# A change to a kernel

A Trainium2 kernel in raw Bass. Each change is traced through the code before it is run; then its result is given, and at the end why.

## The inputs

From the reference program:

~~~python
kernel_name = 'mk_flamingo_gated_d2_seqx_r4_350b77'
~~~

The reference program's inputs, by name, type and shape:

~~~text
x: float32 [8, 112, 256]
ctx_1024: float32 [8, 375, 256]
g_xattn: float32 [2]
g_ffn: float32 [2]
L0_xattn_gamma_x: float32 [256]
L0_xattn_beta_x: float32 [256]
L0_xattn_gamma_l: float32 [256]
L0_xattn_beta_l: float32 [256]
L0_xattn_Wq: float32 [256, 512]
L0_xattn_Wkv: float32 [256, 1024]
L0_xattn_Wo: float32 [512, 256]
L0_ffn_gate_w: float32 [256, 8]
L0_ffn_bias: float32 [8]
L0_ffn_up_w: float32 [8, 256, 1024]
L0_ffn_up_b: float32 [8, 1024]
L0_ffn_down_w: float32 [8, 1024, 256]
L0_ffn_down_b: float32 [8, 256]
L0_ffn_sw_up: float32 [256, 1024]
L0_ffn_sb_up: float32 [1024]
L0_ffn_sw_down: float32 [1024, 256]
L0_ffn_sb_down: float32 [256]
L1_xattn_Wq: float32 [256, 256]
L1_xattn_bq: float32 [256]
L1_xattn_Wk: float32 [256, 256]
L1_xattn_bk: float32 [256]
L1_xattn_Wv: float32 [256, 256]
L1_xattn_bv: float32 [256]
L1_xattn_Wo: float32 [256, 256]
L1_xattn_bo: float32 [256]
L1_ffn_sim_matrix: float32 [256, 16]
L1_ffn_gates: float32 [16]
L1_ffn_q_proj: float32 [16, 256, 64]
L1_ffn_k_proj: float32 [16, 256, 64]
L1_ffn_v_proj: float32 [16, 256, 64]
L1_ffn_o_proj: float32 [16, 64, 256]
~~~

## The kernel

This version passes the check below. Parts that the changes do not touch are left out, as marked.

~~~python
from contextlib import ExitStack
import numpy as np
# ... lines 3 to 8 stand in the diff
P = 128
B, TQ, D = 8, 112, 256
TK = 375
TOK = B * TQ
NT = TOK // P
KC = D // P
CR = TK // 3
H0, DH0 = 8, 64
NK0 = TK + TQ
KP0 = 122
NKP0 = 4 * KP0
E0, FF = 8, 1024
FM = FF // P
H1, DH1 = 16, 16
E1, DH2 = 16, 64
EPS = 1e-5
def positive(v):
    return not isinstance(v, int) or v > 0
def hold(eng, waits_seen):
    eng.sem_inc(waits_seen, 1)
def build(nc, a, out):
    ctx = ExitStack()
    with ctx:
        def sb(name, shape, dt=F32):
            return ctx.enter_context(nc.sbuf_tensor(name, shape, dt))
        def sem(name):
            return ctx.enter_context(nc.semaphore(name))
        ps = ctx.enter_context(nc.psum_tensor("ps", [P, 8, 512], F32))
# ... lines 37 to 46 left out
        x = sb("x", [P, NT, D])
        xn = sb("xn", [P, NT, D])
        xnT = sb("xnT", [P, KC, TOK])
        OT = sb("OT", [P, 4, TOK])
        gate = sb("gate", [P, 4])
        tgate = sb("tgate", [P, 4])
        affine = sb("affine", [P, 4, KC])
        st6 = sb("st6", [P, NT, 6])
        mv = sb("mv", [P, NT, 2])
        veps = sb("veps", [P, NT])
        rstd = sb("rstd", [P, NT])
        negmax = sb("negmax", [P, 4])
# ... lines 59 to 65 stand in the diff
        wexp = sb("wexp", [P, E0, NT])
        wtok = sb("wtok", [P, NT, E0 + 1])
        wT = sb("wT", [E0 + 1, TOK])
        gw = sb("gw", [P, KC, E0])
        gbias = sb("gbias", [P, E0])
        upb_rows = sb("upb_rows", [(E0 + 1) * FM, P])
        upb = sb("upb", [P, (E0 + 1) * FM])
        dnb = sb("dnb", [E0 + 1, D])
        w1 = sb("w1", [P, 4, KC, D])
        b1 = sb("b1", [P, 2, KC])
        bv = sb("bv", [P, D])
        bo = sb("bo", [P, D])
        simm = sb("simm", [P, KC, E1])
        simsq = sb("simsq", [P, KC, E1])
# ... lines 80 to 87 stand in the diff
                n = int(np.prod(shape[1:]))
                names = " ".join("abcd"[:len(shape) - 1])
                v = arena[0:shape[0], at:at + n].rearrange(
                    f"p ({names}) -> p {names}", **dict(zip("abcd", shape[1:])))
                views.append(v)
                at += n
            assert at <= ARENA, at
            return views
        (wq, wkv, wo, cx_0, cx_1, hat_0, hat_1, kvin_0, kvin_1, kaug_0, kaug_1, v_0, v_1, qa_0, qa_1, probs, pT,
         ) = layout(0, [P, KC, H0, P], [P, KC, 1024], [P, 4, D], [CR, 3, D], [CR, 3, D],
                    [CR, 3, D], [CR, 3, D], [P, KC, NKP0], [P, KC, NKP0], [P, H0, NKP0], [P, H0, NKP0],
# ... lines 99 to 108 stand in the diff
                    [TQ, 4, TK], [CR, 2, 3 * TQ])
# ... lines 110 to 129 stand in the diff
        s_fill = sem("constants_made")
        s_seen = sem("waits_seen")
        s_tanh = sem("gates_tanh")
        s_stat, s_rstd, s_xn = sem("stats_done"), sem("rstd_done"), sem("xn_done")
        s_xt, s_xte = sem("xn_transposed"), sem("xnT_ready")
        s_op = sem("outproj_done")
        s_cst, s_cstat, s_crstd, s_hat, s_lat = (sem(n) for n in (
            "ctx_partial_stats", "ctx_stats", "ctx_rstd", "ctx_normed", "latents_in"))
        s_link_v, s_link_p, s_link_a = sem("vector_chain"), sem("pool_chain"), sem("scalar_chain")
        def ring(tag):
            return {n: sem(f"{tag}_{n}") for n in (
                "t1", "q", "k", "v", "t1e", "qe", "ke", "ve", "s", "max", "exp", "rinv",
                "norm", "pt", "pte", "pv", "ote")}
        L0, L1 = ring("l0"), ring("l1")
        s_qt = sem("l1_q_biased")
        s_rlog = sem("router_logits")
# ... lines 146 to 152 stand in the diff
            "squares_ready", "gating_products", "gating_norms", "gating_z", "gating_exp", "gating_ready"))
        s_gsum = sem("gating_sums")
        s_sge, s_sgz = sem("gates_exp"), sem("gates_loaded")
        (s_xb, s_m, s_mx, s_qkv, s_qk, s_qkTe, s_sc, s_scm, s_nm, s_ex, s_ri, s_p2, s_p2e, s_o, s_att, s_mixd, s_mt,
         s_mte) = (sem("f_" + n) for n in (
             "xb", "qkv_products", "mix_step", "qkv_ready", "qk_transposed", "qkT_ready", "scores", "masked", "max",
             "exp", "rinv", "p_transposed", "pT_ready", "o", "att", "mixed", "mix_transposed", "mixT_ready"))
        s_mixg = sem("f_group_used")
        s_out, s_y = sem("out_stored"), sem("y_ready")
        block = ctx.enter_context(nc.Block())
        @block.sync
        def _(sp):
            def ctx_load(n, dst, p):
                sp.dma_start(dst[p], a["ctx"][n, :, :].rearrange("(p t) d -> p t d", t=3)).then_inc(s_cx[p], 16)
            sp.dma_start(x[:, :, :], a["x"].rearrange("b q d -> (b q) d").rearrange("(t p) d -> p t d", p=P)).then_inc(s_x, 16)
            ctx_load(0, cx, 0)
            sp.dma_start(ident[:, :], a["ident"]).then_inc(s_const, 16)
            sp.dma_start(affine[:, :, :].rearrange("p a c -> p (a c)"), a["affine"]).then_inc(s_const, 16)
            sp.dma_start(qsign[:, :], a["qsign"]).then_inc(s_const, 16)
            sp.dma_start(wq, a["wq"].rearrange("(c p) h m -> p c h m", p=P)).then_inc(s_w0, 16)
            sp.dma_start(cos_t[:, :], a["cos"]).then_inc(s_const, 16)
            sp.dma_start(sin_t[:, :], a["sin"]).then_inc(s_const, 16)
            sp.dma_start(wkv, a["wkv"].rearrange("(c p) n -> p c n", p=P)).then_inc(s_w0, 16)
            ctx_load(1, cx, 1)
            sp.dma_start(wo, a["wo"].rearrange("(c p) n -> p c n", p=P)).then_inc(s_w0, 16)
            small = [
# ... lines 179 to 181 left out
                (gbias[:, :], a["rbias"].rearrange("(a n) -> a n", a=1).broadcast_to([P, E0])),
                (upb_rows[0:FM, :], a["sb_up"].rearrange("(m p) -> m p", p=P)),
                (upb_rows[FM:, :], a["up_b"].rearrange("e (m p) -> (e m) p", p=P)),
                (dnb[0:E0, :], a["down_b"]),
                (dnb[E0:E0 + 1, :], a["sb_down"].rearrange("(a n) -> a n", a=1)),
                (b1[:, :, :].rearrange("p a c -> p (a c)"), a["bqk"]),
                (bv[:, :], a["bv"].rearrange("(a n) -> a n", a=1).broadcast_to([P, D])),
                (bo[:, :], a["bo"].rearrange("(a n) -> a n", a=1).broadcast_to([P, D])),
                (simm[:, :, :], a["sim"].rearrange("(c p) e -> p c e", p=P)),
                (gates[:, :], a["gates"].rearrange("(a n) -> a n", a=1).broadcast_to([P, E1])),
            ]
# ... lines 193 to 216 stand in the diff
                for p in (0, 1):
                    sp.wait_ge(L1["t1"], (i * 2 + p + 1) * KC)
                    ctx_load(i * 2 + p + 2, cy, p)
            for t in range(NT):
                sp.wait_ge(s_y, t + 1)
                sp.dma_start(out.rearrange("b q d -> (b q) d")[t * P:(t + 1) * P, :], x[:, t, :]).then_inc(s_out, 16)
            sp.wait_ge(s_out, 16 * NT)
        @block.gpsimd
        def _(pool):
# ... lines 226 to 231 left out
            pool.memset(wtok[:, :, E0:E0 + 1], 1.0).then_inc(s_fill, 1)
# ... lines 233 to 238 left out
            def tile_rstd(k):
                pool.wait_ge(s_stat, k + 1)
                link(pool.tensor_scalar(veps[:, :], mv[:, :, 1], EPS, None, ALU.add))
                pool.tensor_tensor(rstd[:, :], veps[:, :], mhalf[:, 0:NT], ALU.pow).then_inc(s_rstd, 1)
            def ctx_norm(n, p, late=False):
                pool.wait_ge(s_cstat, n + 1)
                hold(pool, s_seen)
                pool.tensor_scalar(vepsc[:, :], mvc[:, :, 1], EPS, None, ALU.add).then_inc(s_crstd, 1)
                pool.wait_ge(s_crstd, 2 * n + 1)
                pool.tensor_tensor(rstdc[:, :], vepsc[:, :], mhalf[0:CR, 0:3], ALU.pow).then_inc(s_crstd, 1)
# ... lines 249 to 252 left out
                for t in range(3):
                    ins = pool.tensor_scalar(hat[p][:, t, :], cx[p][:, t, :], mvc[:, t, 0:1], rstdc[:, t:t + 1],
                                             ALU.subtract, ALU.mult)
                ins.then_inc(s_hat, 1)
            def latents(n, p):
                if positive(n - 1):
                    pool.wait_ge(L0["v"], (n - 1) * 4)
                pool.tensor_copy(kvin[p][:, :, TK:NK0], xnT[:, :, bass.ds(n * TQ, TQ)]).then_inc(s_lat, 1)
            ctx_norm(0, 0)
            tile_rstd(0)
            tile_rstd(1)
            pool.wait_ge(s_xte, NT)
            latents(0, 0)
            ctx_norm(1, 1)
            latents(1, 1)
            with pool.Fori(0, 3) as i:
                for p in (0, 1):
# ... lines 270 to 278 stand in the diff
            def f_rows(n, p):
                if positive(n - 1):
                    pool.wait_ge(s_m, (n - 1) * 8)
                pool.tensor_copy(xb[p], xnT[:, :, bass.ds(n * TQ, TQ)]).then_inc(s_xb, 1)
            f_rows(0, 0)
            f_rows(1, 1)
            with pool.Fori(0, 3) as i:
                f_rows(i * 2 + 2, 0)
                f_rows(i * 2 + 3, 1)
        @block.scalar
        def _(act):
            def xnT_out(k, scale, bias):
                for t in range(NT):
                    act.wait_ge(s_xt, k * NT + t + 1)
                    for c in range(KC):
                        src = ps[:, t, c * P:(c + 1) * P]
                        dst = xnT[:, c, t * P:(t + 1) * P]
                        if scale is None:
                            ins = act.activation(dst, src, ACT.Copy)
                        else:
                            ins = act.activation(dst, src, ACT.Identity, scale=affine[:, scale, c:c + 1],
                                                 bias=affine[:, bias, c:c + 1])
                    ins.then_inc(s_xte, 1)
            act.wait_ge(s_const, 16 * N_CONST)
            def l0_t1(n, p):
                for c in range(KC):
# ... lines 305 to 307 left out
                    act.activation(kvin[p][:, c, 0:TK], ps[:, 5 + c, 0:TK], ACT.Identity,
                                   scale=affine[:, 0, c:c + 1], bias=affine[:, 1, c:c + 1]).then_inc(L0["t1e"], 1)
            def l0_q(n, p):
                for k in range(2):
# ... lines 312 to 315 left out
                    act.activation(qaug[p][:, 4 * k:4 * k + 4, :].rearrange("p h q -> p (h q)"),
                                   ps[:, bank, 0:4 * TQ], ACT.Copy, scale=qsign[:, 0:1]).then_inc(L0["qe"], 1)
            def l0_v(n, p, j):
# ... lines 319 to 321 left out
                act.activation(v0[p][:, j, :], ps[0:KP0, L0_BANK["v", j], :], ACT.Copy).then_inc(L0["ve"], 1)
            def l0_exp(n, h):
# ... lines 324 to 327 left out
                act.activation(probs[:, h % 4, 0:NK0], ps[0:TQ, h % 2, 0:NK0], ACT.Exp, bias=negmax[0:TQ, h % 2:h % 2 + 1],
                               accum_out=rsum[0:TQ, h % 4:h % 4 + 1]).then_inc(L0["exp"], 1)
            def l0_pt(g, h):
# ... lines 331 to 333 left out
                act.activation(pT[:, h % 2, :], ps[0:KP0, 2 + h % 2, 0:4 * TQ], ACT.Copy).then_inc(L0["pte"], 1)
            def l0_ot(n):
                act.wait_ge(L0["pv"], (n + 1) * H0)
                act.activation(OT[:, :, bass.ds(n * TQ, TQ)], ps[:, 4, 0:4 * TQ].rearrange("p (c q) -> p c q", c=4),
                               ACT.Copy).then_inc(L0["ote"], 1)
            def l0_batch(n, p, nxt):
                for h in range(H0):
                    l0_exp(n, h)
                    if nxt:
# ... lines 343 to 358 left out
            with act.Fori(0, 3) as i:
                l0_batch(i * 2 + 1, 1, True)
                l0_batch(i * 2 + 2, 0, True)
            l0_batch(7, 1, False)
            l0_pt(8 * H0 - 2, 6)
            l0_pt(8 * H0 - 1, 7)
            l0_ot(7)
            act.wait_ge(s_small, 16 * N_SMALL)
            act.activation(tgate[:, :], gate[:, :], ACT.Tanh).then_inc(s_tanh, 1)
            act.activation(sgate[:, :], gates[:, :], ACT.Exp, scale=-1.0).then_inc(s_sge, 1)
# ... lines 369 to 391 stand in the diff
            xnT_out(2, None, None)
            def l1_t1(n, p):
                for c in range(KC):
                    act.wait_ge(L1["t1"], n * KC + c + 1)
                    if c == 0 and positive(n - 1):
                        act.wait_ge(L1["v"], (n - 1) * 3)
                    act.activation(ctxT[p][:, c, :], ps[:, 5 + c, 0:TK], ACT.Copy).then_inc(L1["t1e"], 1)
            def l1_k(n, p):
                for c in range(KC):
# ... lines 401 to 403 left out
                    act.activation(kT[p][:, c, :], ps[:, (6, 7)[c], 0:TK], ACT.Identity,
                                   bias=b1[:, 1, c:c + 1]).then_inc(L1["ke"], 1)
            def l1_exp(n, h):
# ... lines 407 to 410 left out
                act.activation(probs1[:, h % 4, :], ps[0:TQ, h % 2, 0:TK], ACT.Exp, bias=negmax[0:TQ, h % 2:h % 2 + 1],
                               accum_out=rsum[0:TQ, h % 4:h % 4 + 1]).then_inc(L1["exp"], 1)
            def l1_pt(g, h):
# ... lines 414 to 416 left out
                act.activation(pT1[:, h % 2, :], ps[0:CR, 2 + h % 2, 0:3 * TQ], ACT.Copy).then_inc(L1["pte"], 1)
            def l1_ot(n):
                act.wait_ge(L1["pv"], (n + 1) * H1)
                act.activation(OT[:, 0:KC, bass.ds(n * TQ, TQ)], ps[:, 4, 0:KC * TQ].rearrange("p (c q) -> p c q", c=KC),
                               ACT.Copy).then_inc(L1["ote"], 1)
            def l1_batch(n, p, nxt):
                for h in range(H1):
                    l1_exp(n, h)
                    if nxt and h == 2:
                        l1_t1(n + 1, 1 - p)
                    if nxt and h == 6:
# ... lines 428 to 435 left out
            with act.Fori(0, 3) as i:
# ... lines 437 to 443 left out
            act.wait_ge(s_xte, 4 * NT)
            act.activation(xsq, xnT[:, :, :], ACT.Square).then_inc(s_gsq, 1)
# ... lines 446 to 448 left out
            def f_att(n, p, step):
                if step == 1:
                    act.wait_ge(s_qk, n + 1)
                    act.activation(qkT, ps[0:DH2, 4, 0:2 * TQ].rearrange("p (a q) -> p a q", a=2), ACT.Copy)\
                       .then_inc(s_qkTe, 1)
                if step == 2:
                    act.wait_ge(s_nm, n + 1)
                    act.activation(pr2, scm, ACT.Exp, bias=am[:, 0:1], accum_out=am[:, 1:2]).then_inc(s_ex, 1)
                if step == 4:
                    act.wait_ge(s_p2, n + 1)
                    act.activation(pT2, ps[0:TQ, 6, 0:TQ], ACT.Copy).then_inc(s_p2e, 1)
                if step == 7:
                    act.wait_ge(s_mt, n + 1)
                    act.activation(mixT[:, :, bass.ds(n * TQ, TQ)].rearrange("p (a k) q -> p a k q", a=2),
                                   ps[:, 4:6, 0:4 * TQ].rearrange("p a (k q) -> p a k q", k=4), ACT.Copy)\
                       .then_inc(s_mte, 1)
            with act.Fori(0, 8) as n:
# ... lines 466 to 468 left out
        def _(dve):
# ... lines 470 to 474 left out
            def ctx_stats(n, p):
                dve.wait_ge(s_cx[p], (n // 2 + 1) * 16 if isinstance(n, int) else n * 8 + (8 if p else 16))
                if positive(n):
                    dve.wait_ge(s_hat, n)
                for t in range(3):
                    ins = dve.bn_stats(st6c[:, t, :], cx[p][:, t, :])
# ... lines 481 to 483 left out
                for t in range(3):
                    ins = dve.bn_aggr(mvc[:, t, :], st6c[:, t, :])
# ... lines 486 to 493 left out
            def tile_norm(k, src, last=True):
                dve.wait_ge(s_rstd, k + 1)
                dve.wait_ge(s_stat, k + 1)
                for t in range(NT):
                    ins = dve.tensor_scalar(xn[:, t, :], src[:, t, :], mv[:, t, 0:1], rstd[:, t:t + 1],
                                            ALU.subtract, ALU.mult)
# ... lines 500 to 503 left out
            def residual(k, g, bias):
                dve.wait_ge(s_tanh, 1)
                for t in range(NT):
                    dve.wait_ge(s_op, k * NT + t + 1)
                    src = ps[:, t, 0:D]
                    if bias is not None:
                        link(dve.tensor_tensor(xn[:, t, :], src, bias[:, :], ALU.add))
                        src = xn[:, t, :]
                    ins = dve.scalar_tensor_tensor(x[:, t, :], src, tgate[:, g:g + 1], x[:, t, :], ALU.mult, ALU.add)
# ... lines 513 to 522 left out
            def l0_k(n, p, m):
# ... lines 524 to 527 left out
                for half in (0, 1):
                    src = ps[64 * half:64 * half + 64, bank, 0:NK0]
                    h = 2 * m + half
                    dve.tensor_tensor(kaug[p][0:64, h, 0:NK0], src, cos_t[64 * half:64 * half + 64, :], ALU.mult)
                    ins = dve.tensor_tensor(kaug[p][64:128, h, 0:NK0], src, sin_t[64 * half:64 * half + 64, :], ALU.mult)
# ... lines 533 to 537 left out
            def softmax_norm(L, g, h, buf, n):
# ... lines 539 to 542 left out
                dve.tensor_scalar(buf[:, r, 0:n], buf[:, r, 0:n], rinv[0:TQ, r:r + 1], None, ALU.mult)\
                   .then_inc(L["norm"], 1)
            def l0_batch(n, p, nxt, stats):
                for h in range(H0):
                    softmax_max(L0, n * H0 + h, h, NK0)
                    if nxt and h >= 4:
# ... lines 549 to 556 left out
            with dve.Fori(0, 2) as i:
# ... lines 558 to 561 left out
            l0_batch(7, 1, False, False)
            softmax_norm(L0, 8 * H0 - 1, 7, probs, NKP0)
            residual(0, 0, None)
            tile_stats(x)
            tile_norm(2, x)
            def bc(v, n):
                return v.unsqueeze(2).broadcast_to([v.shape[0], v.shape[1], n])
            def bcm(v, m):
# ... lines 570 to 575 stand in the diff
            dve.wait_ge(s_rexp, 1)
            link(dve.tensor_scalar(rt[:, 2, :], rt[:, 1, :], 1.0, None, ALU.add))
            link(dve.reciprocal(rt[:, 3, :], rt[:, 2, :]))
            def first_largest(view, m, oh, work, iota_v, top, val, idx):
                link(dve.tensor_reduce(top, view, AX, ALU.max))
                link(dve.tensor_tensor(work, view, bc(top, m), ALU.is_lt))
                link(dve.tensor_scalar(work, work, 1000.0, None, ALU.mult))
                link(dve.tensor_tensor(work, work, iota_v, ALU.add))
                link(dve.tensor_reduce(idx, work, AX, ALU.min))
                link(dve.tensor_tensor(oh, work, bc(idx, m), ALU.is_equal))
            io8 = bcm(iota[:, 0:E0], NT)
            first_largest(rv(3), E0, rv(4), rv(5), io8, rs1[:, 0, :], None, rs1[:, 1, :])
            link(dve.scalar_tensor_tensor(rt[:, 6, :], rt[:, 4, :], -4.0, rt[:, 3, :], ALU.mult, ALU.add))
            first_largest(rv(6), E0, rv(7), rv(8), io8, rs1[:, 2, :], None, rs1[:, 3, :])
            link(dve.tensor_tensor(rs1[:, 4, :], rs1[:, 0, :], rs1[:, 2, :], ALU.add))
            link(dve.tensor_scalar(rs1[:, 4, :], rs1[:, 4, :], 1e-6, None, ALU.add))
            link(dve.reciprocal(rs1[:, 5, :], rs1[:, 4, :]))
            link(dve.tensor_tensor(rt[:, 9, :], rt[:, 4, :], rt[:, 7, :], ALU.add))
            link(dve.tensor_tensor(rt[:, 10, :], rt[:, 9, :], rt[:, 3, :], ALU.mult))
            dve.tensor_tensor(wtok[:, :, 0:E0], rv(10), bc(rs1[:, 5, :], E0), ALU.mult).then_inc(s_route, 1)
            dve.tensor_tensor(wexp[:, :, :].rearrange("p e t -> p t e"), rv(10), bc(rs1[:, 5, :], E0), ALU.mult)\
# ... lines 597 to 612 stand in the diff
                ins = dve.tensor_tensor(acc[:, t, :], acc[:, t, :], down_src(t), ALU.add)
            link(ins)
            link(dve.tensor_scalar(acc[:, :, :], acc[:, :, :], 0.1, None, ALU.mult))
            link(dve.tensor_reduce(rs1[:, 0, :], acc[:, :, :], AX, ALU.max, apply_absolute_value=True))
            link(dve.tensor_scalar(rs1[:, 1, :], rs1[:, 0, :], 1e-6, None, ALU.add))
            link(dve.reciprocal(rs1[:, 2, :], rs1[:, 1, :]))
            link(dve.tensor_tensor(acc[:, :, :], acc[:, :, :], bc(rs1[:, 2, :], D), ALU.mult))
            link(dve.scalar_tensor_tensor(x[:, :, :], acc[:, :, :], tgate[:, 2:3], x[:, :, :], ALU.mult, ALU.add))
            tile_stats(x)
            tile_norm(3, x)
            def l1_q(n, p):
                for c in range(KC):
# ... lines 625 to 627 left out
                    dve.tensor_scalar(qt[:, c, :], ps[:, (7, 5)[c], 0:TQ], b1[:, 0, c:c + 1], 0.25,
                                      ALU.add, ALU.mult).then_inc(s_qt, 1)
                for c in range(KC):
# ... lines 631 to 633 left out
                    dve.tensor_tensor(qm[p][:, 8 * c:8 * c + 8, :], bcm(qt[:, c, :], 8), bc(headmask[:, :], TQ),
                                      ALU.mult).then_inc(L1["qe"], 1)
            def l1_v(n, p, j):
# ... lines 637 to 639 left out
                src = ps[0:CR, (5, 6, 7)[j], 0:D].rearrange("p (g o d) -> p g o d", o=2, d=DH1)
                bias = bv[0:CR, :].rearrange("p (g o d) -> p g o d", o=2, d=DH1)
                dst = vm[p][:, j].rearrange("p (g o) d -> p g o d", o=2)
                for o in (0, 1):
                    ins = dve.tensor_tensor(dst[:, :, o, 16 * o:16 * o + 16], src[:, :, o, :], bias[:, :, o, :], ALU.add)
                ins.then_inc(L1["ve"], 1)
            def l1_batch(n, p, nxt):
                for h in range(H1):
                    softmax_max(L1, n * H1 + h, h, TK)
                    if nxt and h == 4:
                        l1_q(n + 1, 1 - p)
                    if nxt and h in (8, 10, 12):
# ... lines 652 to 659 left out
            with dve.Fori(0, 3) as i:
# ... lines 661 to 668 left out
            link(dve.tensor_copy(n2[:, 0:B], ps[0:TQ, 1, 0:B]))
            dve.tensor_copy(n2[:, B:], ps[0:TQ, 2, 0:E1]).then_inc(s_gsum, 1)
            dve.wait_ge(s_sge, 1)
            link(dve.tensor_scalar(sgate[:, :], sgate[:, :], 1.0, None, ALU.add))
            link(dve.reciprocal(gates[:, :], sgate[:, :]))
            dve.wait_ge(s_gpow, 1)
            link(dve.tensor_scalar(n2[:, :], rn2[:, :], 1e-12, None, ALU.max))
            link(dve.reciprocal(rn2[:, :], n2[:, :]))
            def gv(k):
                return g1[:, k, :].rearrange("p (b e) -> p b e", b=B)
            link(dve.tensor_tensor(gv(0), ps[0:TQ, 0, 0:B * E1].rearrange("p (b e) -> p b e", b=B),
                                   bc(rn2[:, 0:B], E1), ALU.mult))
            link(dve.tensor_tensor(gv(0), gv(0), bcm(rn2[:, B:], B), ALU.mult))
            link(dve.tensor_tensor(gv(0), gv(0), bcm(gates[0:TQ, :], B), ALU.subtract))
            io16 = bcm(iota[0:TQ, :], B)
            first_largest(gv(0), E1, gv(4), gv(5), io16, gs[:, 0, :], None, gs[:, 1, :])
            link(dve.scalar_tensor_tensor(g1[:, 6, :], g1[:, 4, :], -8.0, g1[:, 0, :], ALU.mult, ALU.add))
            first_largest(gv(6), E1, gv(7), gv(8), io16, gs[:, 2, :], None, gs[:, 3, :])
            link(dve.tensor_tensor(g1[:, 9, :], g1[:, 4, :], g1[:, 7, :], ALU.add))
            link(dve.tensor_scalar(gs[:, 4, :], gs[:, 0, :], 0.0, None, ALU.is_le))
            link(dve.tensor_tensor(gv(9), gv(9), bc(gs[:, 4, :], E1), ALU.mult))
            link(dve.tensor_scalar(g1[:, 10, :], g1[:, 0, :], 0.0, None, ALU.is_gt))
            link(dve.tensor_tensor(g1[:, 9, :], g1[:, 9, :], g1[:, 10, :], ALU.add))
            link(dve.tensor_scalar(g1[:, 11, :], g1[:, 0, :], 0.0, None, ALU.max))
            link(dve.tensor_scalar(gs[:, 5, :], gs[:, 0, :], 0.0, None, ALU.max))
            dve.tensor_tensor(gv(1), gv(11), bc(gs[:, 5, :], E1), ALU.subtract).then_inc(s_gz, 1)
            dve.wait_ge(s_gexp, 1)
            link(dve.tensor_tensor(g1[:, 3, :], g1[:, 2, :], g1[:, 9, :], ALU.mult))
            link(dve.tensor_reduce(gs[:, 1, :], gv(3), AX, ALU.add))
            link(dve.reciprocal(gs[:, 2, :], gs[:, 1, :]))
            link(dve.tensor_tensor(rw[:, :, :], gv(3), bc(gs[:, 2, :], E1), ALU.mult))
            def rwe(n, e):
                return rw[:, bass.ds(n, 1), e:e + 1].rearrange("p a b -> p (a b)")
            def f_mix(n, p, g):
# ... lines 703 to 705 left out
                for o, m in ((0, mix0), (1, mix1)):
                    src = ps[0:TQ, g % 4, o * 192:o * 192 + 192]
                    if g == 0:
# ... lines 709 to 711 left out
                        ins = dve.tensor_scalar(m, src, rwe(n, o), None, ALU.mult)
                    else:
                        ins = dve.scalar_tensor_tensor(m, src, rwe(n, 2 * g + o), m, ALU.mult, ALU.add)
                ins.then_inc(s_mx, 1)
                if g == 7:
                    dve.wait_ge(s_mx, n * 8 + 8)
                    dve.tensor_tensor(qkv[:, p, :], mix0, mix1, ALU.add).then_inc(s_qkv, 1)
            def f_att(n, p, step):
                if step == 2:
                    dve.wait_ge(s_sc, n + 1)
                    dve.scalar_tensor_tensor(scm, ps[0:TQ, 5, 0:TQ], 0.125, causal[:, :], ALU.mult, ALU.add)\
                       .then_inc(s_scm, 1)
                    dve.wait_ge(s_scm, n + 1)
                    dve.tensor_reduce(am[:, 0:1], scm, AX, ALU.max, negate=True).then_inc(s_nm, 1)
                if step == 3:
                    dve.wait_ge(s_ex, n + 1)
                    dve.reciprocal(am[:, 2:3], am[:, 1:2]).then_inc(s_ri, 1)
                if step == 5:
                    dve.wait_ge(s_o, n + 1)
                    dve.wait_ge(s_ri, n + 1)
                    dve.tensor_scalar(att, ps[0:TQ, 7, 0:DH2], am[:, 2:3], None, ALU.mult).then_inc(s_att, 1)
                    dve.wait_ge(s_att, n + 1)
                    dve.tensor_tensor(mixed, bcm(att, E1),
                                      bc(rw[:, bass.ds(n, 1), :].rearrange("p a e -> p (a e)"), DH2), ALU.mult)\
# ... lines 736 to 741 left out
            with dve.Fori(0, 3) as i:
# ... lines 743 to 749 left out
            for t in range(NT):
                dve.wait_ge(s_op, 2 * NT + t + 1)
                dve.scalar_tensor_tensor(x[:, t, :], ps[:, t, 0:D], tgate[:, 3:4], x[:, t, :], ALU.mult, ALU.add)\
                   .then_inc(s_y, 1)
        @block.tensor
        def _(pe):
            def T(dst, src, k):
                return pe.transpose(dst, src, ident[0:k, 0:k])
# ... lines 758 to 764 left out
            def l0_t1(n, p):
                pe.wait_ge(s_hat, n + 1)
                for c in range(KC):
                    l0_bank_free(n, "t1", c)
                    for t in range(3):
                        ins = T(ps[:, 5 + c, t * CR:(t + 1) * CR], hat[p][:, t, c * P:(c + 1) * P], CR)
# ... lines 771 to 826 left out
            def l0_batch(n, p, nxt):
                for h in range(H0):
                    l0_s(n, p, h)
                    if nxt:
# ... lines 831 to 840 left out
                    elif positive(n):
# ... lines 842 to 845 left out
            pe.wait_ge(s_xte, NT)
# ... lines 847 to 851 left out
            with pe.Fori(0, 3) as i:
# ... lines 853 to 860 left out
            def out_proj(wt, src, chunks, start_bank=0):
                for t in range(NT):
                    for c in range(chunks):
                        ins = pe.matmul(ps[:, t, 0:D], src[:, c, t * P:(t + 1) * P], wt[:, c, :],
                                        start=(c == 0), stop=(c == chunks - 1))
                    ins.then_inc(s_op, 1)
            pe.wait_ge(L0["ote"], B)
            pe.wait_ge(L0["pte"], B * H0)
            pe.wait_ge(L0["ke"], B * 4)
            out_proj(wo, OT, 4)
            pe.wait_ge(s_small, 16 * N_SMALL)
            T(ps[:, 7, 0:(E0 + 1) * FM], upb_rows[:, :], (E0 + 1) * FM).then_inc(s_upbt, 1)
            xn_T(1, 1)
            pe.wait_ge(s_upbe, 1)
            pe.wait_ge(s_xte, 2 * NT)
            for t in range(NT):
                for c in range(KC):
# ... lines 878 to 920 stand in the diff
            pe.wait_ge(s_route, 2)
            for t in range(NT):
                ins = T(ps[0:E0 + 1, t // 4, (t % 4) * P:(t % 4 + 1) * P], wtok[:, t, :], P)
            ins.then_inc(s_wt, 1)
            pe.wait_ge(s_wte, 1)
            pe.wait_ge(s_acc, (E0 + 1) * NT)
            for t in range(NT):
                ins = pe.matmul(ps[:, 4 + t // 2, (t % 2) * D:(t % 2) * D + D], wT[:, t * P:(t + 1) * P], dnb[:, :],
# ... lines 929 to 931 left out
            pe.wait_ge(s_xte, 3 * NT)
            def l1_t1(n, p):
                pe.wait_ge(s_cx[p], (n // 2 + 5) * 16 if isinstance(n, int) else n * 8 + (8 if p else 16) + 64)
                if positive(n):
                    pe.wait_ge(L1["ve"], n * 3)
                for c in range(KC):
                    for t in range(3):
                        ins = T(ps[:, 5 + c, t * CR:(t + 1) * CR], cy[p][:, t, c * P:(c + 1) * P], CR)
                    ins.then_inc(L1["t1"], 1)
            def l1_q(n, p):
                for k in range(KC):
# ... lines 943 to 948 left out
                    for c in range(KC):
                        ins = pe.matmul(ps[:, bank, 0:TQ], w1[:, 0, c, k * P:(k + 1) * P],
                                        xnT[:, c, bass.ds(n * TQ, TQ)], start=(c == 0), stop=(c == KC - 1))
# ... lines 952 to 960 left out
            def l1_v(n, p, j):
# ... lines 962 to 965 left out
                for c in range(KC):
                    ins = pe.matmul(ps[0:CR, (5, 6, 7)[j], 0:D], ctxT[p][:, c, j * CR:(j + 1) * CR], w1[:, 2, c, :],
# ... lines 968 to 978 left out
            def l1_pt(g, h):
# ... lines 980 to 982 left out
                for j in range(3):
                    ins = T(ps[0:CR, 2 + h % 2, j * TQ:(j + 1) * TQ], probs1[:, h % 4, j * CR:(j + 1) * CR], TQ)
                ins.then_inc(L1["pt"], 1)
            def l1_pv(g, h, n, p):
# ... lines 987 to 991 left out
                pair = h // 2
                r, col = 32 * (pair % 4), (pair // 4) * TQ
# ... lines 994 to 997 left out
            def l1_batch(n, p, nxt):
                for h in range(H1):
                    l1_s(n, p, h)
                    if nxt:
# ... lines 1002 to 1013 left out
                    elif positive(n):
# ... lines 1015 to 1022 left out
            with pe.Fori(0, 3) as i:
# ... lines 1024 to 1031 left out
            pe.wait_ge(L1["ote"], B)
            out_proj(w1[:, 3], OT, KC)
            xn_T(3, 3)
            pe.wait_ge(s_xte, 4 * NT)
            pe.wait_ge(s_gsq, 2)
            for b in range(B):
                for c in range(KC):
                    pe.matmul(ps[0:TQ, 0, b * E1:(b + 1) * E1], xnT[:, c, b * TQ:(b + 1) * TQ], simm[:, c, :],
# ... lines 1040 to 1043 left out
            for c in range(KC):
                ins = pe.matmul(ps[0:TQ, 2, 0:E1], ones[:, 0:TQ], simsq[:, c, :], start=(c == 0), stop=(c == KC - 1))
            ins.then_inc(s_gmm, 1)
            pe.wait_ge(s_wF, 32)
            def f_qkv(n, p, g):
                if g == 0:
                    pe.wait_ge(s_xb, n + 1)
                    if isinstance(n, int) and n == 0:
# ... lines 1052 to 1087 left out
            with pe.Fori(0, 3) as i:
# ... lines 1089 to 1095 left out
            pe.wait_ge(s_mte, B)
            pe.wait_ge(s_mx, 64)
            pe.wait_ge(s_att, B)
# ... lines 1099 to 1105 left out
def constants():
    c = {"ident": np.eye(P, dtype=np.float32)}
    inv = (1.0 / np.float32(10000.0) ** (np.arange(0, DH0, 2, dtype=np.float32) / np.float32(DH0))).astype(np.float32)
    pos = (3 * np.arange(CR)[None, :] + np.arange(3)[:, None]).reshape(-1).astype(np.float32)
# ... lines 1110 to 1119 left out
def kernel(**inputs):
# ... lines 1121 to 1125 left out
    wq = i["L0_xattn_Wq"].reshape(D, H0, DH0)
    arrays = {
# ... lines 1128 to 1131 left out
        "gate_w": i["L0_ffn_gate_w"], "rbias": i["L0_ffn_bias"], "up_w": i["L0_ffn_up_w"], "up_b": i["L0_ffn_up_b"],
# ... lines 1133 to 1149 left out
~~~

## The check

Each version is built for the chip and then run in the instruction-level simulator with its race detector on. The run must end, and the outputs must be finite and agree with the reference within bounds. A version can fail by a data race, a semaphore race, a deadlock, NaN or inf, wrong values, a read of memory that it has not written, or a refusal by the build. The simulator fills memory that was never written with NaN and refuses most reads of bytes that still belong to an earlier tile. The race detector takes semaphore waits and drains, with what follows from them, as order. Queue order serves between TensorE's matmuls and transposes, except in the row-tile case below; on another engine it does not order a compute instruction's write after an earlier compute instruction's read, whatever the distance. It also counts as data races, when nothing orders them, two engines on one PSUM bank and 32-partition quadrant, reads included; two matmuls from different row tiles of one tiling mode into one bank and quadrant; and two Pool instructions in which different Q7 cores both read or both write the same 16 partitions, the cores being counted from each operand's start partition. A wait on an engine's compute instruction covers its earlier compute instructions. Most reads of SBUF or PSUM bytes last written under another tensor's name are refused, padding included.

## Change 1, to the kernel above

~~~diff
--- before.py
+++ after.py
@@ -3,6 +3,7 @@
 import concourse.bass as bass
 from concourse import mybir
 F32 = mybir.dt.float32
+F32R = mybir.dt.float32r
 ALU = mybir.AluOpType
 ACT = mybir.ActivationFunctionType
 AX = mybir.AxisListType.X
@@ -59,7 +60,7 @@
         rsum = sb("rsum", [P, 4])
         rinv = sb("rinv", [P, 4])
         wbuf0 = sb("wbuf0", [P, 2 * FM * D])
-        hbuf = sb("hbuf", [P, 4, TOK])
+        hbuf = sb("hbuf", [P, 2, TOK])
         acc = sb("acc", [P, NT, D])
         rt = sb("rt", [P, 14, NT * E0])
         rs1 = sb("rs1", [P, 6, NT])
@@ -80,8 +81,25 @@
         gates = sb("gates", [P, E1])
         sgate = sb("sgate", [P, E1])
         rw = sb("rw", [TQ, B, E1])
-        ARENA = 26700
-        arena = sb("arena", [P, ARENA])
+        st6c = sb("st6c", [CR, 3, 6])
+        mvc = sb("mvc", [CR, 3, 2])
+        vepsc = sb("vepsc", [CR, 3])
+        rstdc = sb("rstdc", [CR, 3])
+        n2 = sb("n2", [TQ, B + E1])
+        rn2 = sb("rn2", [TQ, B + E1])
+        gs = sb("gs", [TQ, 6, B])
+        am = sb("am", [TQ, 4])
+        ARENA = 27200
+        with nc.sbuf_tensor("arena", [P, ARENA], F32) as arena:
+            pass
+        spare = ExitStack()
+        def split_buf(name, shape):
+            return spare.enter_context(nc.sbuf_tensor(name, shape, F32R))
+        w_hi = [split_buf(f"w_hi{k}", [P, 2 * FM * D]) for k in (0, 1)]
+        w_lo = [split_buf(f"w_lo{k}", [P, 2 * FM * D]) for k in (0, 1)]
+        x_hi, x_lo = split_buf("x_hi", [P, KC, TOK]), split_buf("x_lo", [P, KC, TOK])
+        h_hi, h_lo = split_buf("h_hi", [P, 4, TOK]), split_buf("h_lo", [P, 4, TOK])
+        spare.close()
         def layout(start, *shapes):
             views, at = [], start
             for shape in shapes:
@@ -99,10 +117,6 @@
                     [KP0, 4, 512], [KP0, 4, 512], [P, H0, TQ], [P, H0, TQ], [TQ, 4, NKP0], [KP0, 2, 4 * TQ])
         cx, hat, kvin, kaug = (cx_0, cx_1), (hat_0, hat_1), (kvin_0, kvin_1), (kaug_0, kaug_1)
         v0, qaug = (v_0, v_1), (qa_0, qa_1)
-        st6c = sb("st6c", [CR, 3, 6])
-        mvc = sb("mvc", [CR, 3, 2])
-        vepsc = sb("vepsc", [CR, 3])
-        rstdc = sb("rstdc", [CR, 3])
         (cy_0, cy_1, ctxT_0, ctxT_1, kT_0, kT_1, vm_0, vm_1, qt, qm_0, qm_1, probs1, pT1,
          ) = layout(0, [CR, 3, D], [CR, 3, D], [P, KC, TK], [P, KC, TK], [P, KC, TK], [P, KC, TK],
                     [CR, 3, H1, 32], [CR, 3, H1, 32], [P, KC, TQ], [P, H1, TQ], [P, H1, TQ],
@@ -110,20 +124,14 @@
         cy, ctxT, kT = (cy_0, cy_1), (ctxT_0, ctxT_1), (kT_0, kT_1)
         vm, qm = (vm_0, vm_1), (qm_0, qm_1)
         (wqkv, wo1) = layout(ARENA - 6144 - 2048, [P, KC, E1, 3 * DH2], [P, E1 * DH2 // P, D])
-        (wbuf1,) = layout(ARENA - 4096, [P, 2 * FM * D])
         (mixT, xsq, xb_0, xb_1, qkv, mix0, mix1, qkT, scm, pr2, pT2, att, mixed, g1,
          ) = layout(0, [P, 8, TOK], [P, KC, TOK], [P, KC, TQ], [P, KC, TQ], [TQ, 2, 192], [TQ, 192], [TQ, 192],
                     [DH2, 2, TQ], [TQ, TQ], [TQ, TQ], [TQ, TQ], [TQ, DH2], [TQ, E1, DH2], [TQ, 16, B * E1])
         xb = (xb_0, xb_1)
-        n2 = sb("n2", [TQ, B + E1])
-        rn2 = sb("rn2", [TQ, B + E1])
-        gs = sb("gs", [TQ, 6, B])
-        am = sb("am", [TQ, 4])
-        wbuf = (wbuf0[:, :], wbuf1)
-        def w_up(k):
-            return wbuf[k][:, 0:FM * D].rearrange("p (c n) -> p c n", c=KC)
-        def w_down(k):
-            return wbuf[k][:, FM * D:2 * FM * D].rearrange("p (m n) -> p m n", m=FM)
+        def w_up(w):
+            return w[:, 0:FM * D].rearrange("p (c n) -> p c n", c=KC)
+        def w_down(w):
+            return w[:, FM * D:2 * FM * D].rearrange("p (m n) -> p m n", m=FM)
         s_const, s_x, s_w0, s_small, s_w1, s_wF = (sem(n) for n in (
             "consts_loaded", "x_loaded", "w_l0_loaded", "small_loaded", "w_l1_loaded", "w_l1ffn_loaded"))
         s_cx = [sem("ctx_loaded_even"), sem("ctx_loaded_odd")]
@@ -146,7 +154,10 @@
         s_rexp, s_rz = sem("router_exp"), sem("router_z")
         s_route = sem("router_weights")
         s_upbt, s_upbe = sem("upb_transposed"), sem("upb_ready")
-        s_wl = [sem("expert_w_even"), sem("expert_w_odd")]
+        s_wl = sem("expert_w_loaded")
+        s_whi, s_wsplit = sem("expert_w_high"), sem("expert_w_split")
+        s_xhi, s_xsplit = sem("x_high"), sem("x_split")
+        s_hhi, s_hsplit = sem("h_high"), sem("h_split")
         s_up, s_gelu, s_down, s_acc = (sem(n) for n in ("up_done", "gelu_done", "down_done", "acc_done"))
         s_wt, s_wte, s_bias = sem("wT_done"), sem("wT_ready"), sem("bias_mm_done")
         s_gsq, s_gmm, s_gpow, s_gz, s_gexp, s_grw = (sem(n) for n in (
@@ -193,24 +204,21 @@
             for dst, src in small:
                 sp.dma_start(dst, src).then_inc(s_small, 16)
             assert len(small) == N_SMALL
-            sp.dma_start(w_up(0), a["sw_up"].rearrange("(c p) n -> p c n", p=P)).then_inc(s_wl[0], 16)
-            sp.dma_start(w_down(0), a["sw_down"].rearrange("(m p) n -> p m n", p=P)).then_inc(s_wl[0], 16)
+            sp.dma_start(w_up(wbuf0), a["sw_up"].rearrange("(c p) n -> p c n", p=P)).then_inc(s_wl, 16)
+            sp.dma_start(w_down(wbuf0), a["sw_down"].rearrange("(m p) n -> p m n", p=P)).then_inc(s_wl, 16)
             for k, name in enumerate(("w1q", "w1k", "w1v", "w1o")):
                 sp.dma_start(w1[:, k], a[name].rearrange("(c p) n -> p c n", p=P)).then_inc(s_w1, 16)
             with sp.Fori(0, 3) as i:
                 for p in (0, 1):
                     sp.wait_ge(s_hat, i * 2 + p + 1)
                     ctx_load(i * 2 + p + 2, cx, p)
-            sp.wait_ge(s_op, NT)
-            with sp.Fori(0, 4) as i:
-                for p in (1, 0):
-                    e = i * 2 + (1 - p)
-                    sp.wait_ge(s_down, e * FM + 1)
-                    sp.dma_start(w_up(p), a["up_w"][e, :, :].rearrange("(c p) n -> p c n", p=P)).then_inc(s_wl[p], 16)
-                    sp.dma_start(w_down(p), a["down_w"][e, :, :].rearrange("(m p) n -> p m n", p=P)).then_inc(s_wl[p], 16)
+            with sp.Fori(0, E0) as e:
+                sp.wait_ge(s_wsplit, e * 8 + 8)
+                sp.dma_start(w_up(wbuf0), a["up_w"][e, :, :].rearrange("(c p) n -> p c n", p=P)).then_inc(s_wl, 16)
+                sp.dma_start(w_down(wbuf0), a["down_w"][e, :, :].rearrange("(m p) n -> p m n", p=P)).then_inc(s_wl, 16)
+            sp.wait_ge(s_down, (E0 + 1) * FM)
             ctx_load(0, cy, 0)
             ctx_load(1, cy, 1)
-            sp.wait_ge(s_down, E0 * FM)
             sp.dma_start(wqkv, a["wqkv"].rearrange("(c p) e n -> p c e n", p=P)).then_inc(s_wF, 16)
             sp.dma_start(wo1, a["o_proj"].rearrange("(k p) n -> p k n", p=P)).then_inc(s_wF, 16)
             with sp.Fori(0, 3) as i:
@@ -270,9 +278,9 @@
                     ctx_norm(i * 2 + p + 2, p)
                     latents(i * 2 + p + 2, p)
             tile_rstd(2)
+            tile_rstd(3)
             pool.memset(vm_0[:, :, :, :], 0.0).then_inc(s_fill, 1)
             pool.memset(vm_1[:, :, :, :], 0.0).then_inc(s_fill, 1)
-            tile_rstd(3)
             tile_rstd(4)
             pool.wait_ge(s_gsum, 1)
             pool.tensor_tensor(rn2[:, :], n2[:, :], phalf[0:TQ, 0:B + E1], ALU.pow).then_inc(s_gpow, 1)
@@ -369,23 +377,46 @@
             act.wait_ge(s_upbt, 1)
             act.activation(upb[:, :], ps[:, 7, 0:(E0 + 1) * FM], ACT.Copy).then_inc(s_upbe, 1)
             xnT_out(1, None, None)
+            for j in range(8):
+                c = slice(512 * j, 512 * (j + 1))
+                act.wait_ge(s_wl, 32)
+                act.activation(w_hi[0][:, c], wbuf0[:, c], ACT.Copy).then_inc(s_whi, 1)
+            act.wait_ge(s_xte, 2 * NT)
+            act.activation(x_hi[:, :, :], xnT[:, :, :], ACT.Copy).then_inc(s_xhi, 1)
             act.wait_ge(s_rz, 1)
             act.activation(rt[:, 1, :], rt[:, 0, :], ACT.Exp, scale=-1.0).then_inc(s_rexp, 1)
             act.wait_ge(s_upbe, 1)
-            def gelu(o, m, row):
+            def split_w(o, k, j):
+                if j == 0:
+                    act.wait_ge(s_wl, o * 32 + 32)
+                c = slice(512 * j, 512 * (j + 1))
+                act.activation(w_hi[k][:, c], wbuf0[:, c], ACT.Copy).then_inc(s_whi, 1)
+            def gelu(o, m):
                 u = o * FM + m
                 act.wait_ge(s_up, u + 1)
+                if positive(u - 1):
+                    act.wait_ge(s_hsplit, u - 1)
+                pair = 2 * (m % 2)
+                act.activation(hbuf[:, m % 2, :].rearrange("p (a n) -> p a n", a=2), ps[:, pair:pair + 2, 0:TOK // 2],
+                               ACT.Gelu, bias=upb[:, bass.ds(u, 1)]).then_inc(s_gelu, 1)
+                act.wait_ge(s_gelu, u + 1)
                 if positive(u - 3):
                     act.wait_ge(s_down, u - 3)
-                pair = 2 * (m % 2)
-                act.activation(hbuf[:, m % 4, :].rearrange("p (a n) -> p a n", a=2), ps[:, pair:pair + 2, 0:TOK // 2],
-                               ACT.Gelu, bias=upb[:, bass.ds(row * FM + m, 1)]).then_inc(s_gelu, 1)
-            for m in range(FM):
-                gelu(0, m, 0)
-            with act.Fori(0, 4) as i:
-                for k in (0, 1):
-                    for m in range(FM):
-                        gelu(i * 2 + k + 1, m, i * 2 + k + 1)
+                act.activation(h_hi[:, m % 4, :], hbuf[:, m % 2, :], ACT.Copy).then_inc(s_hhi, 1)
+            def expert(o, k, nxt):
+                for m in range(FM):
+                    gelu(o, m)
+                    if nxt and 2 <= m < 6:
+                        if m == 2 and positive(o):
+                            act.wait_ge(s_down, o * FM)
+                        for j in (2 * m - 4, 2 * m - 3):
+                            split_w(o + 1, 1 - k, j)
+            expert(0, 0, True)
+            with act.Fori(0, 3) as i:
+                expert(i * 2 + 1, 1, True)
+                expert(i * 2 + 2, 0, True)
+            expert(7, 1, True)
+            expert(8, 0, False)
             act.wait_ge(s_wt, 1)
             act.activation(wT[:, 0:4 * P], ps[0:E0 + 1, 0, 0:4 * P], ACT.Copy)
             act.activation(wT[:, 4 * P:], ps[0:E0 + 1, 1, 0:TOK - 4 * P], ACT.Copy).then_inc(s_wte, 1)
@@ -570,6 +601,20 @@
                 return v.unsqueeze(1).broadcast_to([v.shape[0], m, v.shape[1]])
             def rv(k):
                 return rt[:, k, :].rearrange("p (t e) -> p t e", t=NT)
+            def split_w(o, k, j):
+                c = slice(512 * j, 512 * (j + 1))
+                dve.wait_ge(s_whi, o * 8 + j + 1)
+                dve.tensor_tensor(w_lo[k][:, c], wbuf0[:, c], w_hi[k][:, c].bitcast(F32), ALU.subtract)\
+                   .then_inc(s_wsplit, 1)
+            def split_h(o, m):
+                u = o * FM + m
+                dve.wait_ge(s_hhi, u + 1)
+                dve.tensor_tensor(h_lo[:, m % 4, :], hbuf[:, m % 2, :], h_hi[:, m % 4, :].bitcast(F32), ALU.subtract)\
+                   .then_inc(s_hsplit, 1)
+            for j in range(8):
+                split_w(0, 0, j)
+            dve.wait_ge(s_xhi, 1)
+            dve.tensor_tensor(x_lo[:, :, :], xnT[:, :, :], x_hi[:, :, :].bitcast(F32), ALU.subtract).then_inc(s_xsplit, 1)
             dve.wait_ge(s_rlog, 1)
             dve.tensor_tensor(rv(0), ps[:, 7, 0:NT * E0].rearrange("p (t e) -> p t e", t=NT),
                               bcm(gbias[:, :], NT), ALU.add).then_inc(s_rz, 1)
@@ -597,16 +642,34 @@
                .then_inc(s_route, 1)
             def down_src(t):
                 return ps[:, 4 + t // 2, (t % 2) * D:(t % 2) * D + D]
-            dve.wait_ge(s_down, FM)
-            for t in range(NT):
-                dve.tensor_copy(acc[:, t, :], down_src(t)).then_inc(s_acc, 1)
+            def take(o):
+                dve.wait_ge(s_down, o * FM + FM)
+                if positive(o):
+                    dve.wait_ge(s_acc, o * NT)
+                for t in range(NT):
+                    if positive(o):
+                        ins = dve.scalar_tensor_tensor(
+                            acc[:, t, :], down_src(t), wexp[:, bass.ds(o - 1, 1), t:t + 1].rearrange("p a b -> p (a b)"),
+                            acc[:, t, :], ALU.mult, ALU.add)
+                    else:
+                        ins = dve.tensor_copy(acc[:, t, :], down_src(t))
+                    ins.then_inc(s_acc, 1)
+            def expert(o, k, nxt):
+                for m in range(FM):
+                    split_h(o, m)
+                    if m == 1 and positive(o):
+                        take(o - 1)
+                    if nxt and 2 <= m < 6:
+                        for j in (2 * m - 4, 2 * m - 3):
+                            split_w(o + 1, 1 - k, j)
             dve.wait_ge(s_route, 2)
-            with dve.Fori(0, E0) as e:
-                dve.wait_ge(s_down, (e + 2) * FM)
-                dve.wait_ge(s_acc, (e + 1) * NT)
-                for t in range(NT):
-                    dve.scalar_tensor_tensor(acc[:, t, :], down_src(t), wexp[:, bass.ds(e, 1), t:t + 1].rearrange("p a b -> p (a b)"),
-                                             acc[:, t, :], ALU.mult, ALU.add).then_inc(s_acc, 1)
+            expert(0, 0, True)
+            expert(1, 1, True)
+            with dve.Fori(0, 3) as i:
+                expert(i * 2 + 2, 0, True)
+                expert(i * 2 + 3, 1, True)
+            expert(8, 0, False)
+            take(8)
             dve.wait_ge(s_acc, (E0 + 1) * NT)
             dve.wait_ge(s_bias, 1)
             for t in range(NT):
@@ -878,43 +941,48 @@
                     ins = pe.matmul(ps[:, 7, t * E0:(t + 1) * E0], xnT[:, c, t * P:(t + 1) * P], gw[:, c, :],
                                     start=(c == 0), stop=(c == KC - 1))
             ins.then_inc(s_rlog, 1)
+            def three(dst, lhs, rhs, start, stop):
+                (lh, ll), (rh, rl) = lhs, rhs
+                pe.matmul(dst, lh, rh, start=start, stop=False, skip_group_check=True)
+                pe.matmul(dst, lh, rl, start=False, stop=False, skip_group_check=True)
+                return pe.matmul(dst, ll, rh, start=False, stop=stop, skip_group_check=True)
             def up(o, k, m):
                 u = o * FM + m
                 if m == 0:
-                    pe.wait_ge(s_wl[k], o * 16 + (32 if k == 0 else 16))
+                    pe.wait_ge(s_wsplit, o * 8 + 8)
                 if positive(u - 1):
-                    pe.wait_ge(s_gelu, u - 1)
+                    pe.wait_ge(s_hhi, u - 1)
                 for half in range(2):
+                    cols = slice(half * (TOK // 2), (half + 1) * (TOK // 2))
                     for c in range(KC):
-                        ins = pe.matmul(ps[:, 2 * (m % 2) + half, 0:TOK // 2], w_up(k)[:, c, m * P:(m + 1) * P],
-                                        xnT[:, c, half * (TOK // 2):(half + 1) * (TOK // 2)],
-                                        start=(c == 0), stop=(c == KC - 1))
+                        ins = three(ps[:, 2 * (m % 2) + half, 0:TOK // 2],
+                                    [w_up(w[k])[:, c, m * P:(m + 1) * P] for w in (w_hi, w_lo)],
+                                    [v[:, c, cols] for v in (x_hi, x_lo)], c == 0, c == KC - 1)
                 ins.then_inc(s_up, 1)
             def down(o, k, m):
-                pe.wait_ge(s_gelu, o * FM + m + 1)
-                if m == 0:
-                    if isinstance(o, int) and o == 0:
-                        pe.wait_ge(s_rz, 1)
-                    else:
-                        pe.wait_ge(s_acc, o * NT)
+                pe.wait_ge(s_hsplit, o * FM + m + 1)
+                if m == 0 and positive(o):
+                    pe.wait_ge(s_acc, o * NT)
                 for t in range(NT):
-                    ins = pe.matmul(ps[:, 4 + t // 2, (t % 2) * D:(t % 2) * D + D], hbuf[:, m % 4, t * P:(t + 1) * P],
-                                    w_down(k)[:, m, :], start=(m == 0 and t % 2 == 0), stop=(m == FM - 1),
-                                    skip_group_check=True)
+                    ins = three(ps[:, 4 + t // 2, (t % 2) * D:(t % 2) * D + D],
+                                [v[:, m % 4, t * P:(t + 1) * P] for v in (h_hi, h_lo)],
+                                [w_down(w[k])[:, m, :] for w in (w_hi, w_lo)], m == 0 and t % 2 == 0, m == FM - 1)
                 ins.then_inc(s_down, 1)
-            for m in range(FM):
-                up(0, 0, m)
-                if m >= 2:
-                    down(0, 0, m - 2)
-            with pe.Fori(0, 4) as i:
-                for k in (1, 0):
-                    o = i * 2 + (1 if k else 2)
-                    for m in range(FM):
-                        up(o, k, m)
-                        if m >= 2:
-                            down(o, k, m - 2)
-                        else:
-                            down(o - 1, 1 - k, m + 6)
+            def expert(o, k):
+                for m in range(FM):
+                    up(o, k, m)
+                    if m >= 2:
+                        down(o, k, m - 2)
+                    elif positive(o):
+                        down(o - 1, 1 - k, m + 6)
+            pe.wait_ge(s_xsplit, 1)
+            pe.wait_ge(s_rz, 1)
+            expert(0, 0)
+            expert(1, 1)
+            with pe.Fori(0, 3) as i:
+                expert(i * 2 + 2, 0)
+                expert(i * 2 + 3, 1)
+            expert(8, 0)
             down(E0, 0, 6)
             down(E0, 0, 7)
             pe.wait_ge(s_gelu, (E0 + 1) * FM)
~~~

### Trace

1. Inventory, in diff order.
 - `F32R` is added.
 - `hbuf` goes from 4 to 2 slots.
 - `st6c`, `mvc`, `vepsc`, `rstdc`, `n2`, `rn2`, `gs`, `am` move above the arena.
 - `ARENA` becomes 27200. The arena is opened and closed at once, and `w_hi`, `w_lo`, `x_hi`, `x_lo`, `h_hi`, `h_lo` (F32R) are allocated, then released.
 - `wbuf1` goes; `w_up`/`w_down` now take a tensor.
 - Semaphores: one `s_wl`, plus `s_whi`, `s_wsplit`, `s_xhi`, `s_xsplit`, `s_hhi`, `s_hsplit`.
 - SP: the expert loop is gated by `s_wsplit`; cy loads come after all downs.
 - Pool: `tile_rstd(3)` moves before the vm memsets.
 - ACT: hi copies, gelu plus `h_hi`.
 - DVE: lo subtractions, `take`.
 - PE: `three` products per matmul, new waits.

2. Space. The split tensors take 4*4096 + 2*1792 + 2*3584 = 27136 words, under 27200. The arena grows 500 words (2000 B) and `hbuf` shrinks 2*896*4 = 7168 B, so the persistent total falls. Layer-0 layout: 5120 + 3072 + 1952 + 7808 + 4096 + 1792 + 1952 + 896 = 26688, within the assert. Every later `sb` was moved above the close, so no printed tensor lands on the released space. The overlay is deliberate: w_hi at 0..8192, w_lo 8192..16384, x 16384..19968, h 19968..27136.

3. Does the first overlay write hit live layer-0 data? ACT writes `w_hi[0]` over wq/wkv after `xnT_out(1, None, None)`, which waits `s_xt`. PE issues `xn_T(1, 1)` after `out_proj(wo, OT, 4)` and after all attention, and a wait on a compute instruction covers its engine's earlier compute instructions. The pool's `hat`, the ctx DMAs, `kaug`, `v0` and `probs` all fed PE through semaphores before that. DVE writes `w_lo` only after `s_whi`, `x_lo` after `s_xhi`, `h_lo` after `s_hhi`. Covered.

4. Names. Each split tensor is written under its own name before use: `w_hi` by ACT, `w_lo` by DVE, and DVE reads `w_hi[k][:, c].bitcast(F32)` after `s_whi`. On return to arena names, cy, wqkv and wo1 arrive by DMA, vm by memset, and the rest are written before their reads as printed. `layout` for layer 1 ends at 13588, for the last part at 13872; wqkv begins at 19008, clear of both.

5. Does the return trip race? SP waits `s_down` >= 72 before `ctx_load(0, cy, 0)` and wqkv. Downs are 9*8 = 72, so PE has finished with every split tensor, and PE itself had waited `s_wsplit` and `s_hsplit`, covering ACT's and DVE's accesses. The vm memsets now sit behind `tile_rstd(3)`, which waits `s_stat` >= 4. That count comes from `tile_stats(x)` after the FFN, itself after `s_bias`. Had they stayed where they were they would have struck `w_hi[1]` (4536..7608); the move closes this.

6. wbuf0 reuse. SP trip e=0 waits `s_wsplit` >= 8: DVE has finished subtracting o=0, and each subtraction waited ACT's `s_whi`. Loads bring `s_wl` to 64. ACT for o+1=1 waits 1*32+32 = 64. Last, e=7: wait 64, load to 288; ACT for o=8 waits 288. Could two DMAs on one semaphore satisfy a wait partially? Only the full sum of every issued transfer is awaited, and the next pair is issued only after the wait was met.

7. w_hi/w_lo reuse. In `expert(o)`, at m=2 ACT waits `s_down` >= o*8, so expert o-1, which used slot 1-k, is done. DVE's `w_lo` write follows through `s_whi`. PE `up(o, k, 0)` waits `s_wsplit` >= o*8+8, and the eight splits come at m=2..5, j=0..7. All complete.

8. h rings. gelu u writes `hbuf[m % 2]`, waits `s_hsplit` >= u-1, so u-2 was consumed by DVE, which in turn had waited for ACT's own copy of u-2. It then waits `s_gelu` u+1 before reading hbuf back. `h_hi[m % 4]` waits `s_down` >= u-3, i.e. down u-4 done; `h_lo` follows via `s_hhi`. For u=0..3 `positive(u - 3)` is false and slots are fresh.

9. PSUM. up u writes pair m%2 after `s_hhi` >= u-1, so gelu u-2 has read it. down(o,0) waits `s_acc` >= 7*o; `take(o-1)` supplies it. For o=0, bank 7 held router logits: `pe.wait_ge(s_rz, 1)` now precedes all experts. ACT's reads of banks 0..6 are covered by `s_xte` 2*NT. Banks 0 and 1 are reused for wT after `s_gelu` 72.

10. Accumulation. In `three` only the first product carries start. In down, even t starts and clears the bank's bits, as the Trainium skill's PSUM page says for a first matmul; odd t then overwrites its own columns on its first product and adds its next two. up uses one bank per half, starting at c=0. The products hi*hi, hi*lo, lo*hi omit only lo*lo.

11. Deadlock, middle o=3. PE: up(3,0) needs `s_wsplit` 32 from DVE expert(2), then down(2,6), up(3,1), down(2,7) needing `s_hsplit` 24, already issued. `s_down` 24 frees DVE `take(2)`, placed after split_h(3,1), whose gelu needs up(3,1) and `s_down` 22. up(3,2) needs `s_hhi` 25. ACT gelu(3,2) needs `s_down` 23, then split waits 24. down(3,0) needs `s_acc` 21 from take(2). No cycle. At start, DVE splits need only ACT copies; ACT's `s_rz` wait follows `x_hi`, while DVE needs `s_xhi` before rlog. It unwinds.

12. Loop cover. ACT: 0, (1,2)(3,4)(5,6), 7, 8. DVE: 0, 1, three pairs from 2 to 7, 8, then `take(8)`. PE matches, with down(8,6) and down(8,7). `take(0)` copies; `take(o)` uses wexp index o-1, up to 7. upb column u = o*8+m equals the old row*8+m.

13. Operands. Both matmul sides are F32R, N is 448 or 256, output F32 within one bank. DVE inputs are F32 views, all starting at partition 0. The Trainium skill does not say how a float32r write rounds; if it rounds, the low part keeps the remainder.

14. Weighing. No fault found. The riskiest new access is the aliasing of split tensors on the released arena. The `s_xt` chain closes its entry, and `sp.wait_ge(s_down, (E0 + 1) * FM)` with the moved `tile_rstd(3)` closes its exit. What remains uncertain is float32r precision and builder treatment of the released handle. A pass is forecast.

Verdict before the run: it passes the check (chance of passing: 77 in 100).

### Result

The version passed the check.

## Why change 1 passed

A near version failed with a data race:

~~~text
RaceCondition: Single-core race (core 0)
WRITE(w_hi1) without proper synchronization with prior op WRITE(arena) which is Pool instruction #67, but this WRITE is only synchronized with Pool instructions through #66.
Prior Instruction I-298 :  PL Memset out=[dt.float32@arena_set+4536:[[27200, 125], [1, 1536]]] mode=Const constant=0  update:S[constants_made]++1
Current Instruction I-805 : ACT Activation wait:S[expert_w_loaded]>=64 out=[dt.float32r@w_hi1_set:[[4096, 128], [1, 512]]] in=[dt.float32@wbuf0_set:[[4096, 128], [1, 512]], 0, 1, 0] func=ActivationFunctionType.Copy  update:S[expert_w_high]++1
~~~

From that version to this one:

~~~diff
--- before.py
+++ after.py
@@ -279,7 +279,7 @@
                     latents(i * 2 + p + 2, p)
             tile_rstd(2)
+            tile_rstd(3)
             pool.memset(vm_0[:, :, :, :], 0.0).then_inc(s_fill, 1)
             pool.memset(vm_1[:, :, :, :], 0.0).then_inc(s_fill, 1)
-            tile_rstd(3)
             tile_rstd(4)
             pool.wait_ge(s_gsum, 1)
~~~

The place most likely to break is the arena overlay. `vm_0` and `vm_1` occupy words 4536 to 7608 of the arena, and `w_hi[1]` occupies 4096 to 8192. A Pool memset of `vm_0` before the experts therefore shares bytes with ACT's `w_hi` write.

In this version `tile_rstd(3)` stands before both memsets. Its `pool.wait_ge(s_stat, k + 1)` asks for 4, which comes only from the `tile_stats(x)` after the FFN. DVE reaches that after `s_bias`, when all uses of the split buffers are over.

The near version put the memsets straight after `tile_rstd(2)`. The message names Memset I-298 at arena offset 4536 and ACT's I-805 writing `w_hi1`, with ACT synchronized only through Pool #66 while the memset is #67. I-805 waits `expert_w_loaded` >= 64, which does not cover that memset. The only differing line is the place of `tile_rstd(3)`.

The rule, shown by the message, is that a write under a second name over the same bytes needs a synchronization path from the earlier write; another engine's queue position gives none. Before the change the early memsets were harmless: no split buffer existed, and `wbuf1` began at word 22604.

The trace in hindsight. Step 5 decided it: it placed the memsets behind `s_stat` >= 4 and named the overlap with `w_hi[1]` that the near version's message confirms. The recounted numbers agree: 27136 words of split tensors, layouts ending at 26688, 13588 and 13872, `s_wl` reaching 288, `s_down` 72. The pass settles, for the simulator, the released handle and the float32r precision that step 14 left open; on a chip neither was run. Step 3 leans partly on layer-0 lines that are left out.

To carry over. When new buffers are laid over released space, list every other view of those bytes, including early initializations such as memsets on an otherwise idle engine, and find for each the wait that orders it against the new buffers' whole lifetime.
